# A change to a kernel

A Trainium2 kernel in raw Bass. Each change is traced through the code before it is run; then its result is given, and at the end why.

## The inputs

From the reference program:

~~~python
kernel_name = 'mk_xattn_ffn_d1_seqx_r4_190d19'
~~~

The reference program's inputs, by name, type and shape:

~~~text
x: float32 [16, 256, 256]
ctx_1024: float32 [16, 256, 256]
L0_xattn_Wq: float32 [256, 16, 64]
L0_xattn_bq: float32 [16, 64]
L0_xattn_Wk: float32 [256, 16, 64]
L0_xattn_bk: float32 [16, 64]
L0_xattn_Wv: float32 [256, 16, 64]
L0_xattn_bv: float32 [16, 64]
L0_xattn_Wo: float32 [16, 64, 256]
L0_xattn_bo: float32 [256]
L0_ffn_wq: float32 [256, 256]
L0_ffn_bq: float32 [256]
L0_ffn_wk: float32 [256, 256]
L0_ffn_bk: float32 [256]
L0_ffn_wv: float32 [256, 256]
L0_ffn_bv: float32 [256]
L0_ffn_wo: float32 [256, 256]
L0_ffn_bo: float32 [256]
L0_ffn_ln1_g: float32 [256]
L0_ffn_ln1_b: float32 [256]
L0_ffn_ln2_g: float32 [256]
L0_ffn_ln2_b: float32 [256]
L0_ffn_wr: float32 [256, 8]
L0_ffn_w1: float32 [8, 256, 1024]
L0_ffn_b1: float32 [8, 1024]
L0_ffn_w2: float32 [8, 1024, 256]
L0_ffn_b2: float32 [8, 256]
~~~

## The kernel

This version passes the check below. Parts that the changes do not touch are left out, as marked.

~~~python
from contextlib import ExitStack
import concourse.bass as bass
from concourse import mybir
F32 = mybir.dt.float32
F32R = mybir.dt.float32r
BF16 = mybir.dt.bfloat16
I32 = mybir.dt.int32
U32 = mybir.dt.uint32
ALU = mybir.AluOpType
ACT = mybir.ActivationFunctionType
AX_X = mybir.AxisListType.X
P = 128
# ... lines 13 to 15 left out
def xattn_moe(nc, x, ctx, Wq, bq, Wk, bk, Wv, bv, Wo, bo, swq, sbq, swk, sbk, swv, sbv, swo, sbo,
              g1, b1n, g2, b2n, wr, w1, b1, w2, b2, out):
    B, S, D = x.shape
    _, H, HD = Wq.shape
    E, _, F = w1.shape
    T = B * S
    C = -(-T // 4)
    KD, TT = D // P, S // P
# ... lines 24 to 26 left out
    FT = F // P
# ... lines 28 to 30 left out
    SPARE = 256
    n2_d = nc.dram_tensor("n2_rows", (T, D), F32).ap()
# ... lines 33 to 39 stand in the diff
            return whole.enter_context(nc.semaphore(name))
        def psum(name):
            return whole.enter_context(nc.psum_tensor(name, [P, 512], F32))
        def keep(name, shape, dt=F32):
            return whole.enter_context(nc.sbuf_tensor(name, shape, dt))
# ... lines 45 to 47 left out
        Dn = [psum(f"dense{k}") for k in range(2)]
        ident = keep("ident", [P, P])
        macc = keep("mask_totals", [P, 16], BF16)
        ones_b = keep("ones_b", [P, P], BF16)
# ... lines 52 to 57 stand in the diff
        def pair(name, shape):
            return sa(name + "_hi", shape, F32R), sa(name + "_lo", shape, F32R)
# ... lines 60 to 73 left out
        OY = sa("self_out_T", [P, 2, S])
# ... lines 75 to 84 left out
        wrs = sa("wrs", [P, KD, E])
        nm = sa("neg_max", [P, TT, H])
# ... lines 87 to 93 stand in the diff
        st = sa("ln_st", [P, TT, 6])
        zs, xs = ((st, sa(f"mv_{n}", [P, TT, 2]), rs) for n, rs in (("z_n1", rs_zn), ("x_n2", rs_xn)))
        stats = {"z": zs, "n1": zs, "x": xs, "n2": xs}
        R = sa("route", [P, TT, 16])
        mr = sa("masked_ranks", [P, TT, 2, E])
        eq, m1 = mr[:, 0, :, :], mr[:, 1, :, :]
# ... lines 100 to 114 stand in the diff
        XTf = sc("XTf", [P, KD, 256])
        XT = [(sc(f"XTh{k}", [P, KD, 256], F32R), sc(f"XTl{k}", [P, KD, 256], F32R)) for k in range(2)]
        hid = [sc(f"hid{k}", [P, 2, 256]) for k in range(2)]
        HT_ = [(sc(f"Hh{k}", [P, FT, 256], F32R), sc(f"Hl{k}", [P, FT, 256], F32R)) for k in range(2)]
        ys = [sc(f"ys{k}", [P, 2, D]) for k in range(2)]
        idx = [sc(f"idx{k}", [P, 2, 3], U32) for k in range(8)]
# ... lines 121 to 130 stand in the diff
        gate_at = sc("gate_at", [P, NI])
        ex = sc("ex", [P, NT, E])
# ... lines 133 to 135 left out
        ld_w = [sem(f"ld_wt{k}") for k in range(3)]
# ... lines 137 to 144 stand in the diff
        rs_link = {n: sem(f"rs_link_{n}") for n in ("x", "z", "n1", "n2")}
        bn_link = {n: sem(f"bn_link_{n}") for n in ("x", "z", "n1", "n2")}
        ln_done = {n: sem(f"ln_{n}") for n in ("x", "z", "n1", "n2")}
        dense_full, dense_hi, dense_free = ([sem(f"dense{k}_{n}") for k in range(2)] for n in ("full", "hi", "free"))
# ... lines 149 to 158 left out
        st_base, st_n2, st_r = sem("st_base"), sem("st_n2"), sem("st_r")
        qk_stored = [[sem(f"stored_{n}{t}") for t in range(KD)] for n in "qk"]
        qk_placed = [[sem(f"placed_{n}{t}") for t in range(KD)] for n in "qk"]
        shift_placed = sem("shift_placed")
# ... lines 163 to 169 stand in the diff
            return buf.rearrange("p (k n) -> p k n", k=KD)
# ... lines 171 to 185 left out
        def first(b, n=1):
            return isinstance(b, int) and b < n
        def hold(eng, s, value):
            eng.wait_ge(s, value)
            if not isinstance(value, int):
                eng.nop(nofuse=True)
        class Chain:
            def __init__(self, eng, s, per, b, done=0):
                self.eng, self.s, self.at, self.per, self.n = eng, s, b * per, per, done
            def __call__(self, ins):
                self.n += 1
                ins.then_inc(self.s, 1)
                self.eng.wait_ge(self.s, self.at + self.n)
            def done(self):
                assert self.n == self.per, self.n
        LOOP, LOOP_END = 4, B - 3
        def iterations(eng, body):
            for i in range(LOOP):
                body(i)
            with eng.Fori(LOOP, LOOP_END) as i:
# ... lines 206 to 211 stand in the diff
            def __init__(self, order):
# ... lines 213 to 236 left out
        def dense(job):
            return Dn[dbank[job]]
        def is_full(job, i):
            return dense_full[dbank[job]], D_USE[dbank[job]].upto(job, i)
# ... lines 241 to 312 left out
        def pe_X1(pe, i, t):
# ... lines 314 to 321 left out
            for q in range(TT):
                at = slice(q * P, (q + 1) * P)
# ... lines 324 to 456 left out
        def pe_P3aT(pe, i):
# ... lines 458 to 461 left out
            pe_transpose_in(pe, O2, dense("P3aT")).then_inc(dense_full[dbank["P3aT"]], 1)
# ... lines 463 to 468 left out
        def pe_P3bT(pe, i):
# ... lines 470 to 473 left out
            pe_transpose_in(pe, n2, dense("P3bT")).then_inc(dense_full[dbank["P3bT"]], 1)
        def pe_logits(pe, i):
# ... lines 476 to 479 left out
            for t in range(TT):
                for k in range(KD):
# ... lines 482 to 496 stand in the diff
            pe.matmul(o[:, 16:32], ones_b[:, :], mm[0], start=False, stop=False)
            last = pe.matmul(o[:, 16:32], ones_b[:, :], macc[:, :], start=False, stop=True)
            last.then_inc(dense_full[dbank["ranks"]], 1)
        def pe_biases(pe):
# ... lines 501 to 505 left out
            for t in range(KD):
# ... lines 507 to 515 stand in the diff
            "xt_ready", "relu_done", "h_hi", "h_ready", "y_ready"))
# ... lines 517 to 520 left out
        gate_gathered = [[sem(f"gate_gathered{k}_{q}") for q in range(2)] for k in range(2)]
# ... lines 522 to 529 stand in the diff
        TB, MB, YB = Sp[0], [Sp[1], Sn[0], Sn[1], Op[0]], [Op[1], Dn[0]]
# ... lines 531 to 545 left out
        def c_M1(pe, j, k):
            g, e2 = j * 8 + k, k // 4
            if k % 4 == 0:
                pe.wait_ge(we_lo, (j * 2 + e2 + 1) * 2)
# ... lines 550 to 559 left out
        def c_M2(pe, j, k):
            g, e2, r = j * 8 + k, (k // 4) % 2, k % 2
# ... lines 562 to 570 left out
        def _(pe):
# ... lines 572 to 670 left out
            for k in range(2):
# ... lines 672 to 680 stand in the diff
                    if k < 7 or not (isinstance(j, int) and j == NG // 8 - 1):
# ... lines 682 to 688 left out
        def _(act):
# ... lines 690 to 695 left out
            def T(i, n):
# ... lines 697 to 699 left out
                act.wait_ge(*is_full(job, i))
                act.activation((zT, cT)[n][0], bank(dense(job)), ACT.Copy).then_inc(dense_hi[dbank[job]], 1)
            def q(i, n):
# ... lines 703 to 705 left out
                act.wait_ge(*is_full(job, i))
# ... lines 707 to 710 left out
            def v(i, n, half):
# ... lines 712 to 714 left out
                act.wait_ge(*is_full(job, i))
# ... lines 716 to 718 left out
            def neg_y(i):
# ... lines 720 to 728 stand in the diff
                if not has(b):
# ... lines 730 to 742 left out
            def xt_out(i, p):
# ... lines 744 to 747 left out
                act.activation(PT[:, 0, :], Sp[0][:, :], ACT.Copy).then_inc(scoresT_free[0], 1)
            def ot(i, p):
# ... lines 750 to 752 left out
                act.activation(OT[:, p, :], Op[0][:, 0:S], ACT.Copy).then_inc(ot_ready, 1)
# ... lines 754 to 766 left out
            def P3bT(i):
                if not has(i - 3):
                    return
                act.wait_ge(*is_full("P3bT", i))
                affine("P3bT", g2c, b2c).then_inc(dense_free[dbank["P3bT"]], 1)
            def P2T(i):
                if not has(i - 1):
                    return
                act.wait_ge(*is_full("P2T", i))
                affine("P2T", g1c, b1c).then_inc(dense_free[dbank["P2T"]], 1)
            def P2(i, job):
                if not has(i - 1):
                    return
                act.wait_ge(*is_full(job, i))
                if job == "P2v":
                    act.activation(Vs[:, :, :, 0:SD], dense(job)[:, :].rearrange("p (t h r) -> p t h r", t=TT, r=SD),
                                   ACT.Copy).then_inc(dense_free[dbank[job]], 1)
# ... lines 784 to 792 left out
            def P3aT(i):
                if not has(i - 2):
# ... lines 795 to 800 stand in the diff
            split_hi([1])
# ... lines 802 to 809 left out
            q(-1, 2)
# ... lines 811 to 816 stand in the diff
                T(i, 0)
# ... lines 818 to 858 left out
                x_exp(i, 0)
# ... lines 860 to 874 stand in the diff
                if not (first(j) and k == 0):
# ... lines 876 to 880 left out
            def relu(j, k):
# ... lines 882 to 884 left out
                for c in range(5):
                    if c < 4:
                        act.wait_ge(m1_full, g * 4 + c + 1)
# ... lines 888 to 893 left out
                    if c:
                        act.wait_ge(relu_done, g * 4 + c)
                        if c == 1 and not (first(j) and k < 2):
# ... lines 897 to 904 stand in the diff
            act.wait_ge(exb_in, 2)
# ... lines 906 to 915 left out
        def _(dve):
            def f32(ap):
                return ap.bitcast(F32)
# ... lines 919 to 1031 left out
            def ynorm(i, g):
# ... lines 1033 to 1043 left out
                dve.tensor_tensor(O2[:, :, g * 4 * SD:(g + 1) * 4 * SD].rearrange("p q (a c) -> p q a c", a=4),
                                  o[:, :, :, 0:SD], r.unsqueeze(3).to_broadcast([P, TT, 4, SD]),
                                  ALU.mult).then_inc(dense_free[dbank[job]], 1)
            def XO_add(i):
# ... lines 1048 to 1050 left out
                dve.wait_ge(*is_full("XOm", i))
# ... lines 1052 to 1063 left out
            def z1_add(i):
# ... lines 1065 to 1067 left out
                dve.wait_ge(*is_full("P3am", i))
# ... lines 1069 to 1072 left out
            def over(ap, n=TT):
                return ap.unsqueeze(2).to_broadcast([P, n, E])
# ... lines 1075 to 1081 stand in the diff
                    if not first(b):
# ... lines 1083 to 1101 left out
                       .then_inc(masks_ready, 1)
# ... lines 1103 to 1112 stand in the diff
                                           ALU.add))
                    dve.tensor_tensor(macc[:, :], macc[:, :], M[:, 1, :, :].rearrange("p a e -> p (a e)"), ALU.add)\
                       .then_inc(macc_ready, 1)
                    dve.wait_ge(*is_free("ranks", b + 3))
                    link(dve.tensor_reduce(R[:, :, 8:10], mr[:, :, :, :], AX_X, ALU.add))
                elif part == 1:
                    link(dve.tensor_scalar(slot[:, :, :], R[:, :, 10:12], -float(C), float(E * C), ALU.mult, ALU.add))
                    link(dve.tensor_tensor(slot[:, :, 0], slot[:, :, 0], R[:, :, 8], ALU.add))
                    link(dve.scalar_tensor_tensor(slot[:, :, 1], slot[:, :, 1], float(C - 1), R[:, :, 9],
                                                  ALU.add, ALU.subtract))
# ... lines 1123 to 1134 stand in the diff
            T_lo(-1, 0)
            T_lo(-1, 1)
# ... lines 1137 to 1144 stand in the diff
            k(-1, 0)
# ... lines 1146 to 1151 left out
            k(-1, 2)
# ... lines 1153 to 1158 stand in the diff
                x_max(i, 2)
                if first(i):
                    dve.wait_ge(bias_full, 1)
                    dve.tensor_tensor(bo_r[:, :], Op[1][:, 0:D], bo_r[:, :], ALU.add)
                    dve.tensor_tensor(sbo_r[:, :], Op[1][:, D:2 * D], sbo_r[:, :], ALU.add).then_inc(bias_ready, 1)
# ... lines 1164 to 1221 left out
                y_max(i, 6)
# ... lines 1223 to 1252 stand in the diff
                r1, r2, f1, f2, v1, v2 = (Rv[:, :, c] for c in range(8, 14))
                dve.tensor_tensor(ex[:, :, :], Rv[:, :, 0:E], over(v1, NT), ALU.subtract).then_inc(exb_in, 1)
                dve.tensor_tensor(bb[2][:, :], v2, v1, ALU.subtract).then_inc(exb_in, 1)
# ... lines 1256 to 1269 left out
                dve.scalar_tensor_tensor(gate[:, :, 1], bb[5][:, :], KEEP, bb[7][:, :], ALU.mult, ALU.mult)\
# ... lines 1271 to 1283 stand in the diff
                if not (first(j) and k < 2):
                    dve.wait_ge(m1_full, (g - 1) * 4)
                dve.tensor_copy(XT[r][0][:, :, :], XTf[:, :, :]).then_inc(xt_hi, 1)
                dve.wait_ge(xt_hi, g + 1)
                dve.tensor_tensor(XT[r][1][:, :, :], XTf[:, :, :], f32(XT[r][0][:, :, :]),
                                  ALU.subtract).then_inc(xt_ready, 1)
            def hid_lo(j, k):
                g = j * 8 + k
                for c in range(4):
                    dve.wait_ge(h_hi, g * 4 + c + 1)
                    o = slice(2 * c, 2 * c + 2)
                    dve.tensor_tensor(HT_[k % 2][1][:, o, :], hid[c % 2][:, :, :], f32(HT_[k % 2][0][:, o, :]),
                                      ALU.subtract).then_inc(h_ready, 1)
            def y_out(j, k):
                g, r, e2 = j * 8 + k, k % 2, (k // 4) % 2
                dve.wait_ge(m2_full, g + 1)
                if not (first(j) and k < 2):
                    dve.wait_ge(y_added[r], (j * 4 + (k - r) // 2) * 32)
                if k % 4 == 0:
                    dve.wait_ge(ld_b2[e2], (j + (k // 8)) * 16 + 16)
                dve.tensor_tensor(ys[r][:, :, :], bank(YB[r]), b2e[e2][:, :].unsqueeze(1).to_broadcast([P, 2, D]),
                                  ALU.add).then_inc(y_sum, 1)
                dve.wait_ge(y_sum, g + 1)
                for q in range(2):
# ... lines 1308 to 1314 stand in the diff
                for k in range(8):
# ... lines 1316 to 1325 left out
        def _(pool):
            n = [0]
            def link(ins):
                n[0] += 1
                ins.then_inc(pool_link, 1)
                hold(pool, pool_link, n[0])
            link(pool.memset(ident[:, :], 0.0))
            link(pool.affine_select(out=ident[:, :], in_=ident[:, :], compare_op=ALU.not_equal, fill=1.0, base=0,
                                    pattern=[[-1, P]], channel_multiplier=1))
            pool.memset(neghalf[:, :], -0.5).then_inc(pool_consts, 1)
            pool.wait_ge(pool_consts, 1)
            def rsqrt(name, b):
                _, mv, rs = stats[name]
                hold(pool, mv_done[name], b + 1)
                pool.tensor_scalar(rs[:, :], mv[:, :, 1], EPS, None, ALU.add).then_inc(rs_link[name], 1)
# ... lines 1341 to 1346 left out
            link(pool.affine_select(out=upper[:, :], in_=upper[:, :], compare_op=ALU.is_gt, fill=0.0, base=0,
                                    pattern=[[1, P]], channel_multiplier=-1))
            link(pool.memset(ones_b[:, :], 1.0))
            pool.memset(macc[:, :], 0.0).then_inc(macc_ready, 1)
            link(pool.memset(Vs[:, :, :, :], 1.0))
# ... lines 1352 to 1378 stand in the diff
                hold(pool, ld_r, b * 16 + 16)
                if first(b):
                    hold(pool, bias_ready, 1)
                pool.tensor_tensor(xb[:, :, :], xb[:, :, :], both(bo_r), ALU.add).then_inc(xb_ready, 1)
            def base(b):
# ... lines 1384 to 1387 left out
                pool.tensor_tensor(xk[:, :, :], zk[:, :, :], xk[:, :, :], ALU.add).then_inc(base_ready, 1)
            def keep_copies(b):
# ... lines 1390 to 1397 left out
                pool.tensor_tensor(zk[:, :, :], z[:, :, :], both(sbo_r), ALU.add).then_inc(zk_ready, 1)
# ... lines 1399 to 1411 left out
            def body(i):
# ... lines 1413 to 1416 left out
                norm_p(i, 4)
# ... lines 1418 to 1424 stand in the diff
                keep_copies(i - 1)
# ... lines 1426 to 1428 left out
            rsqrt("x", 1)
# ... lines 1430 to 1444 stand in the diff
                    hold(pool, cx_full, g - 3)
                if not first(j):
                    hold(pool, y_added[k % 2], (j * 4 + k // 2 - 3) * 32)
                pool.tensor_copy(idx[k][:, :, :], ids_all[:, bass.ds(j * 16 + 2 * k, 2), :]).then_inc(idx_copied, 1)
                hold(pool, idx_copied, g + 1)
                for q in range(2):
                    pool.indirect_dma_start(Xg[r][:, q, :], None, n2_d,
                                            bass.IndirectOffsetOnAxis(idx[k][:, q, 0:1], 0),
                                            bounds_check=T - 1, oob_is_err=False).then_inc(gath[r][q], 16)
            def gather_gate(j, k):
                for q in range(2):
                    pool.indirect_dma_start(slot_gate[k % 4][:, q:q + 1], None, gates_d,
                                            bass.IndirectOffsetOnAxis(idx[k][:, q, 1:2], 0),
                                            bounds_check=2 * T - 1, oob_is_err=False).then_inc(gate_gathered[k % 2][q], 16)
            def add_y(j, k):
                g, r = j * 8 + k, k % 2
                hold(pool, y_ready, g + 1)
                if not (first(j) and k == 0):
                    hold(pool, y_added[1 - r], (j * 4 + (k + 1) // 2) * 32)
# ... lines 1464 to 1469 stand in the diff
            hold(pool, gates_stored, 16)
# ... lines 1471 to 1488 left out
        def _(sp):
# ... lines 1490 to 1521 left out
            load_weights([2])
# ... lines 1523 to 1534 stand in the diff
                sp.wait_ge(scores_free[0], S_USE[0].upto("negy", i))
# ... lines 1536 to 1560 left out
            def body(i):
                place_shifts(i)
                if has(i + 2):
                    sp.wait_ge(*is_full("T1", i))
# ... lines 1565 to 1568 left out
                if has(i - 3):
                    sp.wait_ge(slots_ready, i - 2)
# ... lines 1571 to 1573 left out
                if has(i - 2):
                    sp.wait_ge(base_ready, i - 1)
                    sp.dma_start(tokens(out[0:T, :], i - 2), xk[:, :, :]).then_inc(st_base, 16)
# ... lines 1577 to 1579 left out
                if has(i - 2):
                    sp.wait_ge(ln_done["n2"], i - 1)
                    sp.dma_start(tokens(n2_d, i - 2), n2[:, :, :]).then_inc(st_n2, 16)
                if has(i):
# ... lines 1584 to 1610 stand in the diff
                    .then_inc(ld_b1[e2], 16)
# ... lines 1612 to 1622 stand in the diff
                        load_expert(j * 2 + 2 + k // 4, k // 4)
# ... lines 1624 to 1630 left out
def kernel(**inputs):
# ... lines 1632 to 1636 left out
    for name in _INS:
        a = np.ascontiguousarray(inputs[name])
        arrays[f"in_{name}"] = a
        args.append(nc.dram_tensor(f"in_{name}", a.shape, mybir.dt.from_np(a.dtype), kind="ExternalInput").ap())
# ... lines 1641 to 1646 left out
~~~

## The check

Each version is built for the chip and then run in the instruction-level simulator with its race detector on. The run must end, and the outputs must be finite and agree with the reference within bounds. A version can fail by a data race, a semaphore race, a deadlock, NaN or inf, wrong values, a read of memory that it has not written, or a refusal by the build. The simulator fills memory that was never written with NaN and refuses most reads of bytes that still belong to an earlier tile.

## Change 1, to the kernel above

~~~diff
--- before.py
+++ after.py
@@ -33,7 +33,6 @@
     gates_d = nc.dram_tensor("gate_rows", (T * 2, 1), F32).ap()
     route_d = nc.dram_tensor("route_rows", (B, P, TT * 16), F32).ap()
     qk_d = [nc.dram_tensor(f"self_{n}_rows", (H, 3, SD, S), F32).ap() for n in "qk"]
-    slot_d = [nc.dram_tensor(f"slot_tokens_{j}", (E * C, 1), I32).ap() for j in range(2)]
     whole = ExitStack()
     with whole:
         def sem(name):
@@ -52,6 +51,9 @@
         upper = keep("upper_b", [P, P], BF16)
         desc = keep("desc", [P, E])
         g2c, b2c = keep("g2c", [P, KD]), keep("b2c", [P, KD])
+        NI = E * C // P
+        count_up, slot_pos, spare_id = keep("count_up", [P, P]), keep("slot_pos", [P, NI]), keep("spare_id", [P, NI])
+        slot_ids = keep("slot_ids", [P, 2, NI])
         part_a = ExitStack()
         def sa(name, shape, dt=F32):
             return part_a.enter_context(nc.sbuf_tensor(name, shape, dt))
@@ -87,7 +89,6 @@
         nmy = sa("self_neg_max", [P, TT, H])
         bvc, sbvc = nmy[:, 0, 0:HT], nmy[:, 0, HT:HT + KD]
         my = OY[:, 1, :]
-        spare_ids, no_ids = (OY[:, k, 0:E * C // P].bitcast(I32) for k in range(2))
         by_tile = sa("by_tile", [P, 4, TT])
         neghalf, tok_f, rs_zn, rs_xn = (by_tile[:, k, :] for k in range(4))
         den, rcx, rcy = sa("den", [P, 2, 4]), sa("rcx", [P, 2, 4]), sa("rcy", [P, TT * 4])
@@ -100,15 +101,18 @@
         L2 = sa("L2", [P, TT, E])
         M = sa("masks", [P, TT, 2, E], BF16)
         slot, oob = L2[:, :, 0:2], L2[:, :, 2:4]
-        slot_u = sa("slot_u", [P, TT, 2], U32)
-        tok_i = sa("tok_i", [P, TT], I32)
+        slot_u = sa("slot_u", [P, TT, 2], I32)
+        slot_lohi, slot_at = sa("slot_lohi", [P, 2, TT, 2], I32), sa("slot_at", [P, 2, TT, 2])
+        hot_lo, hot_hi = sa("hot_lo", [P, TT, 2, P]), sa("hot_hi", [P, TT, 2, NI])
         part_a.close()
         part_c = ExitStack()
         def sc(name, shape, dt=F32):
             return part_c.enter_context(nc.sbuf_tensor(name, shape, dt))
         w1s, w2s = sc("w1s", [P, KD, F]), sc("w2s", [P, FT, D])
-        W1 = [(sc(f"W1h{k}", [P, KD, F], F32R), sc(f"W1l{k}", [P, KD, F], F32R)) for k in range(2)]
-        W2 = [(sc(f"W2h{k}", [P, FT, D], F32R), sc(f"W2l{k}", [P, FT, D], F32R)) for k in range(2)]
+        W1, W2 = [], []
+        for k in range(2):
+            W1.append((sc(f"W1h{k}", [P, KD, F], F32R), sc(f"W1l{k}", [P, KD, F], F32R)))
+            W2.append((sc(f"W2h{k}", [P, FT, D], F32R), sc(f"W2l{k}", [P, FT, D], F32R)))
         b1e = [sc(f"b1e{k}", [P, FT]) for k in range(2)]
         b2e = [sc(f"b2e{k}", [P, D]) for k in range(2)]
         Xg = [sc(f"Xg{k}", [P, 2, D]) for k in range(4)]
@@ -121,10 +125,7 @@
         slot_gate = [sc(f"slot_gate{k}", [P, 2]) for k in range(4)]
         NT = T // P
         Ra = sc("route_all", [P, B, TT, 16])
-        NI = E * C // P
-        tabs, tabf = sc("tabs", [NI, 2, P], I32), sc("tabf", [NI, 2, P])
-        spos_i, spos = sc("spos_i", [NI, P], I32), sc("spos", [NI, P])
-        own_e, cnt_own = sc("own_e", [NI, E]), sc("cnt_own", [NI, 1])
+        first_own, ids_f, ids_m = (sc(n, [P, NI]) for n in ("first_own", "ids_f", "ids_m"))
         cnt = sc("cnt", [P, 2 * E])
         ids_all = sc("ids_all", [P, NI, 3], U32)
         ids_i, gate_row = (sc(n, [P, NI], I32) for n in ("ids_i", "gate_row"))
@@ -137,8 +138,7 @@
         ld_small, ld_x, ld_c, ld_r = sem("ld_small"), sem("ld_x"), sem("ld_c"), sem("ld_r")
         w_hi, w_lo = sem("w_hi"), sem("w_lo")
         pool_consts, pool_rest = sem("pool_consts"), sem("pool_rest")
-        zeroed = [sem("table0_zeroed"), sem("table1_spare")]
-        spare_zeroed, spare_ready = sem("spare_zeroed"), sem("spare_ready")
+        spare_zeroed = sem("spare_zeroed")
         bias_full, bias_ready = sem("bias_full"), sem("bias_ready")
         mv_done = {n: sem(f"mv_{n}") for n in ("x", "z", "n1", "n2")}
         rs_done = {n: sem(f"rs_{n}") for n in ("x", "z", "n1", "n2")}
@@ -163,7 +163,6 @@
         ld_self = sem("ld_self")
         route_link, masks_ready, macc_ready = sem("route_link"), sem("masks_ready"), sem("macc_ready")
         slots_ready = sem("slots_ready")
-        scattered = sem("scattered")
         def split(src, w):
             return [(src, w[0], w[1])]
         def wide(buf):
@@ -206,6 +205,8 @@
                 body(i)
             for i in range(LOOP_END, B + 3):
                 body(i)
+        def is_late(i):
+            return isinstance(i, int) and i == B
         def has(b):
             return not isinstance(b, int) or 0 <= b < B
         class Uses:
@@ -482,15 +483,24 @@
                     last = pe.matmul(dense("logits")[:, t * E:(t + 1) * E], tf[:, k, t * P:(t + 1) * P], wrs[:, k, :],
                                      start=k == 0, stop=k == KD - 1)
             last.then_inc(dense_full[dbank["logits"]], 1)
+        def pe_slots(pe, o):
+            for a in range(2):
+                for t in range(TT):
+                    last = pe.matmul(o[:, a * NI:(a + 1) * NI], hot_lo[:, t, a, :], hot_hi[:, t, a, :],
+                                     start=t == 0, stop=t == TT - 1)
+            return last
         def pe_ranks(pe, i):
             b = i - 3
             if not has(b):
                 return
             wait_dense(pe, "ranks", i)
+            o = dense("ranks")
+            if has(b - 1):
+                pe.wait_ge(slots_ready, b)
+                pe_slots(pe, o[:, P:P + 2 * NI])
             pe.wait_ge(masks_ready, b + 1)
             pe.wait_ge(macc_ready, b + 1)
             mm = [M[:, t, :, :].rearrange("p a e -> p (a e)") for t in range(TT)]
-            o = dense("ranks")
             pe.matmul(o[:, 0:16], upper[:, :], mm[0], start=True, stop=False)
             pe.matmul(o[:, 0:16], ones_b[:, :], macc[:, :], start=False, stop=True)
             pe.matmul(o[:, 16:32], upper[:, :], mm[1], start=True, stop=False)
@@ -507,9 +517,8 @@
                 last = pe.matmul(Op[1][:, D:2 * D], sbvc[:, t:t + 1].to_broadcast([P, P]), swos[:, t, :],
                                  start=t == 0, stop=t == KD - 1)
             last.then_inc(bias_full, 1)
-        cnt_full, idsT_full = sem("cnt_full"), sem("idsT_full")
-        xt_hi, pool_link, pool_b2, ld_tab2 = (sem(n) for n in (
-            "xt_hi", "pool_link", "pool_b2", "ld_tab2"))
+        cnt_full, slots_full = sem("cnt_full"), sem("slots_full")
+        xt_hi, pool_link = sem("xt_hi"), sem("pool_link")
         ld_b1, ld_b2 = [sem(f"ld_b1_{k}") for k in range(2)], [sem(f"ld_b2_{k}") for k in range(2)]
         cx_full, m1_full, m2_full = sem("cx_full"), sem("m1_full"), sem("m2_full")
         xt_ready, relu_done, h_hi, h_ready, y_ready = (sem(n) for n in (
@@ -522,8 +531,8 @@
         ld_w1, ld_w2 = sem("ld_w1"), sem("ld_w2")
         we_hi, we_lo = sem("we_hi"), sem("we_lo")
         y_added = [sem(f"y_added{k}") for k in range(2)]
-        b_link, ids_sel, ids_ready, pool_b = sem("b_link"), sem("ids_sel"), sem("ids_ready"), sem("pool_b")
-        ld_route, ld_tab = sem("ld_route"), sem("ld_tab")
+        b_link, ids_ready = sem("b_link"), sem("ids_ready")
+        ld_route = sem("ld_route")
         exb_in, exb = sem("exb_in"), sem("exb")
         gates_ready = sem("gates_ready")
         NG = E * C // 256
@@ -672,9 +681,8 @@
                 pe.wait_ge(dense_free[k], D_USE[k].total())
             pe.wait_ge(macc_ready, B + 1)
             pe.matmul(Dn[1][:, 0:16], ones_b[:, :], macc[:, :], start=True, stop=True).then_inc(cnt_full, 1)
-            pe.wait_ge(ids_sel, 1)
-            pe.transpose(Dn[0][:, 0:NI], tabf[:, 0, :], ident[0:NI, 0:NI])
-            pe.transpose(Dn[0][:, NI:2 * NI], tabf[:, 1, :], ident[0:NI, 0:NI]).then_inc(idsT_full, 1)
+            pe.wait_ge(slots_ready, B)
+            pe_slots(pe, Dn[0][:, 0:2 * NI]).then_inc(slots_full, 1)
             c_T(pe, 0, 0)
             def body_c(j):
                 for k in range(8):
@@ -720,9 +728,6 @@
                 if not has(i - 2):
                     return
                 act.wait_ge(negy_full, i - 1)
-                if first(i - 2):
-                    for s in zeroed:
-                        act.wait_ge(s, 16)
                 act.activation(my[0:H, :].bitcast(F32R), Sn[0][0:H, 0:S], ACT.Copy).then_inc(scores_free[0], 1)
             def x_exp(i, t):
                 b = x1_batch(i, t)
@@ -795,6 +800,15 @@
                     return
                 act.wait_ge(*is_full("P3aT", i))
                 act.activation(O2T[:, :, :], bank(dense("P3aT")), ACT.Copy).then_inc(dense_free[dbank["P3aT"]], 1)
+            def weights(e, e2):
+                act.wait_ge(ld_w1, e * 16 + 16)
+                if not first(e, 2):
+                    act.wait_ge(m1_full, (e - 1) * 16)
+                act.activation(W1[e2][0][:, :, :], w1s[:, :, :], ACT.Copy).then_inc(we_hi, 1)
+                act.wait_ge(ld_w2, e * 16 + 16)
+                if not first(e, 2):
+                    act.wait_ge(m2_full, (e - 1) * 4)
+                act.activation(W2[e2][0][:, :, :], w2s[:, :, :], ACT.Copy).then_inc(we_hi, 1)
             split_hi([0])
             T(-1, 0)
             T(-1, 1)
@@ -811,6 +825,8 @@
             v(-1, 1, 0)
             q(-1, 3)
             def body(i):
+                if is_late(i - 1):
+                    weights(0, 0)
                 P3bT(i)
                 v(i, 0, 1)
                 neg_y(i)
@@ -860,15 +876,6 @@
                 ot(i, 7)
                 x_exp(i, 1)
             iterations(act, body)
-            def weights(e, e2):
-                act.wait_ge(ld_w1, e * 16 + 16)
-                if not first(e, 2):
-                    act.wait_ge(m1_full, (e - 1) * 16)
-                act.activation(W1[e2][0][:, :, :], w1s[:, :, :], ACT.Copy).then_inc(we_hi, 1)
-                act.wait_ge(ld_w2, e * 16 + 16)
-                if not first(e, 2):
-                    act.wait_ge(m2_full, (e - 1) * 4)
-                act.activation(W2[e2][0][:, :, :], w2s[:, :, :], ACT.Copy).then_inc(we_hi, 1)
             def xtf(j, k):
                 g = j * 8 + k
                 act.wait_ge(cx_full, g + 1)
@@ -897,8 +904,6 @@
                             act.wait_ge(m2_full, g - 1)
                         act.activation(HT_[k % 2][0][:, 2 * c - 2:2 * c, :], hid[(c - 1) % 2][:, :, :],
                                        ACT.Copy).then_inc(h_hi, 1)
-            act.wait_ge(ids_ready, 1)
-            weights(0, 0)
             xtf(0, 0)
             act.wait_ge(exb_in, 1)
             act.activation(ex[:, :, :], ex[:, :, :], ACT.Exp).then_inc(exb, 1)
@@ -1075,7 +1080,7 @@
             def router(b, part):
                 if not has(b):
                     return
-                link = Chain(dve, route_link, 20, b, 3 * part)
+                link = Chain(dve, route_link, 21, b, 3 * part)
                 L = R[:, :, 0:E]
                 if part == 0:
                     dve.wait_ge(*is_full("logits", b + 3))
@@ -1103,10 +1108,13 @@
             def ranks(b, part):
                 if not has(b):
                     return
-                link = Chain(dve, route_link, 20, b, (11, 13, 16)[part])
+                link = Chain(dve, route_link, 21, b, (11, 13, 16)[part])
                 if part == 0:
                     dve.wait_ge(*is_full("ranks", b + 3))
                     dve.wait_ge(masks_ready, b + 1)
+                    if has(b - 1):
+                        dve.tensor_tensor(slot_ids[:, :, :], slot_ids[:, :, :],
+                                          dense("ranks")[:, P:P + 2 * NI].rearrange("p (a n) -> p a n", a=2), ALU.add)
                     dve.tensor_tensor(mr[:, :, :, :], dense("ranks")[:, 0:32].rearrange("p (t a e) -> p t a e", t=TT, a=2),
                                       M[:, :, :, :], ALU.mult).then_inc(dense_free[dbank["ranks"]], 1)
                     link(dve.tensor_tensor(macc[:, :], macc[:, :], M[:, 0, :, :].rearrange("p a e -> p (a e)"),
@@ -1123,12 +1131,26 @@
                 else:
                     link(dve.tensor_scalar(oob[:, :, :], R[:, :, 8:10], float(C), FAR, ALU.is_ge, ALU.mult))
                     link(dve.tensor_tensor(slot[:, :, :], slot[:, :, :], oob[:, :, :], ALU.add))
-                    if not first(b):
-                        dve.wait_ge(scattered, b * 64)
-                    link(dve.tensor_copy(tok_i[:, :], tok_f[:, :]))
-                    link(dve.tensor_scalar(tok_f[:, :], tok_f[:, :], float(S), None, ALU.add))
-                    dve.tensor_copy(slot_u[:, :, :], slot[:, :, :]).then_inc(slots_ready, 1)
+                    link(dve.tensor_copy(slot_u[:, :, :], slot[:, :, :]))
+                    dve.tensor_scalar(slot_lohi[:, 0, :, :], slot_u[:, :, :], P - 1, None, ALU.bitwise_and)
+                    link(dve.tensor_scalar(slot_lohi[:, 1, :, :], slot_u[:, :, :], 7, None, ALU.logical_shift_right))
+                    link(dve.tensor_copy(slot_at[:, :, :, :], slot_lohi[:, :, :, :]))
+                    for t in range(TT):
+                        for a in range(2):
+                            dve.tensor_scalar(hot_lo[:, t, a, :], count_up[:, :], slot_at[:, 0, t, a:a + 1], None, ALU.is_equal)
+                            last = dve.tensor_scalar(hot_hi[:, t, a, :], count_up[:, 0:NI], slot_at[:, 1, t, a:a + 1],
+                                                     tok_f[:, t:t + 1], ALU.is_equal, ALU.mult)
+                    last.then_inc(slots_ready, 1)
+                    dve.wait_ge(slots_ready, b + 1)
+                    dve.tensor_scalar(tok_f[:, :], tok_f[:, :], float(S), None, ALU.add)
                     link.done()
+            def weights(e, e2):
+                dve.wait_ge(we_hi, e * 2 + 1)
+                dve.tensor_tensor(W1[e2][1][:, :, :], w1s[:, :, :], f32(W1[e2][0][:, :, :]),
+                                  ALU.subtract).then_inc(we_lo, 1)
+                dve.wait_ge(we_hi, e * 2 + 2)
+                dve.tensor_tensor(W2[e2][1][:, :, :], w2s[:, :, :], f32(W2[e2][0][:, :, :]),
+                                  ALU.subtract).then_inc(we_lo, 1)
             lnx_stats(0)
             lnx_apply(0)
             split_lo([0])
@@ -1137,8 +1159,6 @@
             split_lo([1])
             dve.wait_ge(ld_small, 16 * SMALL)
             dve.wait_ge(pool_rest, 1)
-            dve.tensor_scalar(spare_ids, spare_ids, SPARE - 1, T, ALU.bitwise_and, ALU.bitwise_or)\
-               .then_inc(spare_ready, 1)
             dve.tensor_scalar(bqc[:, :], bqc[:, :], XS, None, ALU.mult).then_inc(bq_scaled, 1)
             dve.wait_ge(bq_scaled, 1)
             lnx_stats(1)
@@ -1153,6 +1173,8 @@
             x_rec(-1, 1)
             k(-1, 3)
             def body(i):
+                if is_late(i - 1):
+                    weights(0, 0)
                 xt_out(i, 0, (0, 1))
                 lnz_stats(i - 1)
                 T_lo(i, 0)
@@ -1223,30 +1245,27 @@
                 XO_add(i)
                 y_max(i, 7)
             iterations(dve, body)
-            link = Chain(dve, b_link, 27, 0)
-            dve.wait_ge(ld_tab, 16)
-            dve.wait_ge(ld_tab2, 16)
-            dve.wait_ge(pool_b, 3)
+            link = Chain(dve, b_link, 25, 0)
             dve.wait_ge(cnt_full, 1)
             link(dve.tensor_copy(cnt[:, :], Dn[1][:, 0:16]))
-            link(dve.tensor_copy(tabf[:, :, :], tabs[:, :, :]))
-            link(dve.tensor_scalar(spos_i[:, :], spos_i[:, :], C - 1, None, ALU.bitwise_and))
-            link(dve.tensor_copy(spos[:, :], spos_i[:, :]))
-            link(dve.tensor_tensor(own_e[:, :], own_e[:, :], cnt[0:NI, 0:E], ALU.mult))
-            link(dve.tensor_reduce(cnt_own[:, :], own_e[:, :], AX_X, ALU.add))
-            link(dve.tensor_scalar(spos[:, :], spos[:, :], cnt_own[:, 0:1], None, ALU.is_lt))
-            link(dve.tensor_tensor(tabf[:, 0, :], tabf[:, 0, :], tabf[:, 1, :], ALU.subtract))
-            link(dve.tensor_tensor(tabf[:, 0, :], tabf[:, 0, :], spos[:, :], ALU.mult))
-            link(dve.tensor_tensor(tabf[:, 0, :], tabf[:, 0, :], tabf[:, 1, :], ALU.add))
-            dve.tensor_scalar(tabf[:, 1, :], spos[:, :], -1.0, 1.0, ALU.mult, ALU.add).then_inc(ids_sel, 1)
-            dve.wait_ge(idsT_full, 1)
-            dve.tensor_scalar(ids_all[:, :, 0], Dn[0][:, 0:NI], float(T - 1), None, ALU.min)
-            link(dve.tensor_scalar(ids_i[:, :], Dn[0][:, 0:NI], float(T - 1), None, ALU.min))
+            link(dve.tensor_tensor(first_own[:, :].rearrange("p (e c) -> p e c", e=E),
+                                   slot_pos[:, :].rearrange("p (e c) -> p e c", e=E), over(cnt[:, 0:E], E), ALU.is_lt))
+            dve.wait_ge(slots_full, 1)
+            link(dve.tensor_tensor(slot_ids[:, :, :], slot_ids[:, :, :],
+                                   Dn[0][:, 0:2 * NI].rearrange("p (a n) -> p a n", a=2), ALU.add))
+            link(dve.tensor_tensor(ids_f[:, :], slot_ids[:, 0, :], slot_ids[:, 1, :], ALU.subtract))
+            link(dve.tensor_tensor(ids_f[:, :], ids_f[:, :], first_own[:, :], ALU.mult))
+            link(dve.tensor_tensor(ids_f[:, :], ids_f[:, :], slot_ids[:, 1, :], ALU.add))
+            link(dve.scalar_tensor_tensor(ids_m[:, :], ids_f[:, :], 0.0, spare_id[:, :], ALU.is_equal, ALU.mult))
+            link(dve.scalar_tensor_tensor(ids_f[:, :], ids_f[:, :], -1.0, ids_m[:, :], ALU.add, ALU.add))
+            dve.tensor_scalar(ids_all[:, :, 0], ids_f[:, :], float(T - 1), None, ALU.min)
+            link(dve.tensor_scalar(ids_i[:, :], ids_f[:, :], float(T - 1), None, ALU.min))
             link(dve.tensor_scalar(gate_row[:, :], ids_i[:, :], P - 1, 6, ALU.bitwise_and, ALU.logical_shift_left))
             link(dve.tensor_scalar(ids_i[:, :], ids_i[:, :], 7, 1, ALU.logical_shift_right, ALU.logical_shift_left))
             link(dve.tensor_tensor(gate_at[:, :], gate_row[:, :], ids_i[:, :], ALU.add))
-            dve.tensor_copy(ids_all[:, :, 2], Dn[0][:, 0:NI])
-            dve.tensor_tensor(ids_all[:, :, 1], gate_at[:, :], Dn[0][:, NI:2 * NI], ALU.add).then_inc(ids_ready, 1)
+            link(dve.tensor_tensor(gate_at[:, :], gate_at[:, :], first_own[:, :], ALU.subtract))
+            dve.tensor_copy(ids_all[:, :, 2], ids_f[:, :])
+            dve.tensor_scalar(ids_all[:, :, 1], gate_at[:, :], 1.0, None, ALU.add).then_inc(ids_ready, 1)
             def gates():
                 dve.wait_ge(ld_route, 16)
                 Rv = Ra[:, :, :, :].rearrange("p b t c -> p (b t) c")
@@ -1271,13 +1290,6 @@
                    .then_inc(gates_ready, 1)
                 link.per = link.n
                 link.done()
-            def weights(e, e2):
-                dve.wait_ge(we_hi, e * 2 + 1)
-                dve.tensor_tensor(W1[e2][1][:, :, :], w1s[:, :, :], f32(W1[e2][0][:, :, :]),
-                                  ALU.subtract).then_inc(we_lo, 1)
-                dve.wait_ge(we_hi, e * 2 + 2)
-                dve.tensor_tensor(W2[e2][1][:, :, :], w2s[:, :, :], f32(W2[e2][0][:, :, :]),
-                                  ALU.subtract).then_inc(we_lo, 1)
             def xt_split(j, k):
                 g, r = j * 8 + k, k % 2
                 dve.wait_ge(xtf_ready, g + 1)
@@ -1308,7 +1320,6 @@
                     dve.wait_ge(gate_gathered[r][q], (j * 4 + (k - r) // 2) * 16 + 16)
                     last = dve.tensor_scalar(ys[r][:, q, :], ys[r][:, q, :], slot_gate[k % 4][:, q:q + 1], None, ALU.mult)
                 last.then_inc(y_ready, 1)
-            weights(0, 0)
             xt_split(0, 0)
             gates()
             def body_c(j):
@@ -1352,27 +1363,21 @@
             few = nm[:, 0, 0:E].bitcast(I32)
             link(pool.iota(few, pattern=[[-1, E]], base=E, channel_multiplier=0))
             link(pool.tensor_copy(desc[:, :], few))
-            link(pool.memset(OY[:, 1, 0:E * C // P], 0.0))
-            link(pool.iota(tok_i[:, :], pattern=[[P, TT]], base=0, channel_multiplier=1))
-            link(pool.tensor_copy(tok_f[:, :], tok_i[:, :]))
+            some = slot_ids[:, :, :].rearrange("p a n -> p (a n)").bitcast(I32)
+            link(pool.iota(some[:, 0:TT], pattern=[[P, TT]], base=1, channel_multiplier=1))
+            link(pool.tensor_copy(tok_f[:, :], some[:, 0:TT]))
+            link(pool.iota(some, pattern=[[1, P]], base=0, channel_multiplier=0))
+            link(pool.tensor_copy(count_up[:, :], some))
+            link(pool.iota(some[:, 0:NI], pattern=[[0, E], [P, C // P]], base=0, channel_multiplier=1))
+            link(pool.tensor_copy(slot_pos[:, :], some[:, 0:NI]))
+            link(pool.iota(some[:, 0:NI], pattern=[[0, NI * P // SPARE], [P, SPARE // P]], base=T + 1, channel_multiplier=1))
+            link(pool.tensor_copy(spare_id[:, :], some[:, 0:NI]))
+            link(pool.memset(slot_ids[:, :, :], 0.0))
             link(pool.memset(O2[:, :, :], 0.0))
-            link(pool.iota(spare_ids, pattern=[[1, E * C // P]], base=0, channel_multiplier=E * C // P))
             for s in range(2):
                 link(pool.memset(SK[64 * s + 32:64 * s + 64, :, :].bitcast(F32), 1.0))
             pool.memset(R[:, :, :], 0.0).then_inc(pool_rest, 1)
             pool.wait_ge(ld_small, 16 * SMALL)
-            def scatter(b):
-                if not has(b):
-                    return
-                hold(pool, slots_ready, b + 1)
-                if first(b):
-                    for s in zeroed:
-                        hold(pool, s, 16)
-                for t in range(TT):
-                    for a in range(2):
-                        pool.indirect_dma_start(slot_d[a], bass.IndirectOffsetOnAxis(slot_u[:, t, a:a + 1], 0),
-                                                tok_i[:, t:t + 1], None, bounds_check=E * C - 1,
-                                                oob_is_err=False).then_inc(scattered, 16)
             def xb_bias(b):
                 if not has(b):
                     return
@@ -1418,7 +1423,6 @@
                 rs("x", i + 2)
                 norm_p(i, 5)
                 norm_p(i, 6)
-                scatter(i - 3)
                 norm_p(i, 7)
                 rs("n2", i - 2)
                 base(i - 2)
@@ -1430,15 +1434,6 @@
             norm_p(-1, 0)
             norm_p(-1, 1)
             iterations(pool, body)
-            hold(pool, ld_tab, 16)
-            pool.iota(spos_i[:, :], pattern=[[1, P]], base=0, channel_multiplier=P).then_inc(pool_b, 1)
-            pool.memset(own_e[:, :], 1.0).then_inc(pool_b2, 1)
-            hold(pool, pool_b2, 1)
-            pool.affine_select(out=own_e[:, :], in_=own_e[:, :], compare_op=ALU.is_ge, fill=0.0, base=0,
-                               pattern=[[-(C // P), E]], channel_multiplier=1).then_inc(pool_b2, 1)
-            hold(pool, pool_b2, 2)
-            pool.affine_select(out=own_e[:, :], in_=own_e[:, :], compare_op=ALU.is_ge, fill=0.0, base=C // P - 1,
-                               pattern=[[C // P, E]], channel_multiplier=-1).then_inc(pool_b, 2)
             def gather_x(j, k):
                 g, r = j * 8 + k, k % 4
                 if not (first(j) and k < 4):
@@ -1464,6 +1459,7 @@
                 for q in range(2):
                     pool.indirect_dma_start(out, bass.IndirectOffsetOnAxis(idx[k][:, q, 2:3], 0), ys[r][:, q, :], None,
                                             compute_op=ALU.add).then_inc(y_added[r], 16)
+            hold(pool, st_n2, B * 16)
             hold(pool, ids_ready, 1)
             for k in range(3):
                 gather_x(0, k)
@@ -1523,12 +1519,19 @@
             sp.wait_ge(ln_done["x"], 1)
             load_x(1)
             sp.wait_ge(pool_rest, 1)
-            sp.wait_ge(spare_ready, 1)
-            for a, ids in enumerate((no_ids, spare_ids)):
-                sp.dma_start(slot_d[a].rearrange("(p c) a -> p (c a)", p=P), ids).then_inc(zeroed[a], 16)
             sp.dma_start(out[T:T + SPARE, :].rearrange("(t p) d -> p t d", p=P), O2[:, :, :]).then_inc(spare_zeroed, 16)
             for dst, src in ((Wos, Wo.rearrange("h d n -> (h d) n")), (swqs, swq), (swks, swk), (swvs, swv), (swos, swo)):
                 sp.dma_start(dst[:, :, :], by_row(src)).then_inc(ld_self, 16)
+            def at(a, e, pattern):
+                return a[bass.ds(e, 1)].rearrange(pattern, p=P) if not isinstance(e, int) else \
+                    a[e:e + 1].rearrange(pattern, p=P)
+            def load_w(e):
+                if not first(e):
+                    sp.wait_ge(we_lo, e * 2 - 1)
+                sp.dma_start(w1s[:, :, :], at(w1, e, "a (k p) f -> p (a k) f")).then_inc(ld_w1, 16)
+                if not first(e):
+                    sp.wait_ge(we_lo, e * 2)
+                sp.dma_start(w2s[:, :, :], at(w2, e, "a (f p) d -> p (a f) d")).then_inc(ld_w2, 16)
             def place_shifts(i):
                 if not has(i - 2):
                     return
@@ -1584,27 +1587,18 @@
                     if has(i - 1):
                         sp.wait_ge(xk_ready, i)
                     load_r(i)
+                if is_late(i):
+                    sp.wait_ge(*is_full("v11", B - 1))
+                    load_w(0)
             body(-1)
             iterations(sp, body)
             for s in (st_base, st_n2, st_r):
                 sp.wait_ge(s, B * 16)
-            sp.wait_ge(scattered, B * 64)
             sp.wait_ge(cnt_full, 1)
-            for a in range(2):
-                sp.dma_start(tabs[:, a, :], slot_d[a].rearrange("(n p) a -> n (p a)", p=P))\
-                    .then_inc((ld_tab, ld_tab2)[a], 16)
+            sp.wait_ge(slots_full, 1)
             sp.dma_start(Ra[:, :, :, :].rearrange("p b t c -> p b (t c)"),
                          route_d.rearrange("b p c -> p b c")).then_inc(ld_route, 16)
-            def at(a, e, pattern):
-                return a[bass.ds(e, 1)].rearrange(pattern, p=P) if not isinstance(e, int) else \
-                    a[e:e + 1].rearrange(pattern, p=P)
-            def load_expert(e, e2):
-                if not first(e):
-                    sp.wait_ge(we_lo, e * 2 - 1)
-                sp.dma_start(w1s[:, :, :], at(w1, e, "a (k p) f -> p (a k) f")).then_inc(ld_w1, 16)
-                if not first(e):
-                    sp.wait_ge(we_lo, e * 2)
-                sp.dma_start(w2s[:, :, :], at(w2, e, "a (f p) d -> p (a f) d")).then_inc(ld_w2, 16)
+            def load_b(e, e2):
                 if not first(e, 2):
                     sp.wait_ge(y_ready, (e - 1) * 4)
                 sp.dma_start(b1e[e2][:, :], at(b1, e, "a (f p) -> p (a f)"), allow_slow_non_contiguous=True)\
@@ -1612,11 +1606,15 @@
                 sp.dma_start(b2e[e2][:, :], (b2[e] if isinstance(e, int) else
                                              b2[bass.ds(e, 1), :].rearrange("a d -> (a d)")).partition_broadcast(P))\
                     .then_inc(ld_b2[e2], 16)
-            load_expert(0, 0)
-            load_expert(1, 1)
+            def load_expert(e, e2):
+                load_w(e)
+                load_b(e, e2)
+            load_b(0, 0)
+            load_b(1, 1)
             sp.wait_ge(gates_ready, 1)
             sp.dma_start(gates_d.rearrange("(p c) a -> p (c a)", p=P), gate[:, :, :].rearrange("p c j -> p (c j)"))\
                 .then_inc(gates_stored, 16)
+            load_w(1)
             def body_c(j):
                 for k in range(8):
                     if k % 4 == 2 and not (isinstance(j, int) and j == NG // 8 - 1):
~~~

### Trace

1. Hunks in order.
 - `slot_d` goes; `count_up`, `slot_pos`, `spare_id`, `slot_ids` enter the kept space.
 - `spare_ids`/`no_ids` (views of `OY`) go. `slot_u` turns I32, `tok_i` goes; `slot_lohi`, `slot_at`, `hot_lo`, `hot_hi` join part A.
 - `W1`/`W2` are allocated expert by expert. `tabs`, `tabf`, `spos*`, `own_e`, `cnt_own` give way to `first_own`, `ids_f`, `ids_m`.
 - Semaphores `zeroed`, `spare_ready`, `scattered`, `ids_sel`, `idsT_full`, `pool_b*`, `ld_tab*` go; `slots_full` enters.
 - PE gains `pe_slots` in the ranks bank and, at the end, in `Dn[0]`.
 - ACT and DVE run `weights(0, 0)` in trip B+1; SP runs `load_w(0)` at the end of trip B.
 - DVE router/ranks chain 20 to 21, new one-hot code; the id block is rewritten.
 - Pool setup, scatter and tail change, with a new `hold(pool, st_n2, B * 16)`. SP splits `load_expert`.

2. Sizes. `some` is `[P, 2*NI]` and is copied whole into `count_up` `[P, 128]`, so 2·NI = 128 and NI = 64. Then E·C = 8192, T = 4096, C = 1024, and with S = 256, B = 16. KD = 2 and D = 256; `HT_` filled in four pairs gives FT = 8, F = 1024. The pattern `[[0, E], [P, C // P]]` is 8 × 8 = 64 columns, and `[[0, 32], [P, 2]]` is 64 as well. `over(cnt[:, 0:E], E)` is [P, 8, 8] against `(e c)` = 8 × 8. Shapes agree.

3. Setup on Pool. `some` is written by an iota and copied out four times, each under `link`, which holds until completion, and finally `link(pool.memset(slot_ids..., 0.0))`. All precede `pool_rest`, which DVE awaits. `count_up`, `slot_pos`, `spare_id`, `tok_f`, `slot_ids` are therefore written before their first reads. `tok_f` starts at token + 1, so zero can mean empty.

4. Chain counts. Part 0 links 2 (11 to 13), part 1 links 3 (to 16), part 2 links oob, slot add, `slot_u`, second `slot_lohi`, `slot_at`: 5, to 21. `link.done()` asserts 21 and holds. The `b_link` constant falls by 2 while 14 printed links become 13. With `b` = 0, `at` is 0, and `link.per = link.n` precedes `done`, so the constant is never tested.

5. One-hot construction. The low seven bits and the bits above land in `slot_lohi`, converted into `slot_at`. The first `slot_lohi` write has no increment, but the second follows it and is awaited before the copy. `hot_hi` uses two `[P, 1]` scalars of the same dtype, both fp32; the Trainium skill's vector engine page requires the same dtype. An overflowing slot has FAR added; FAR's definition is left out, but it was already beyond `bounds_check=E * C - 1`, so its high part exceeds 63 unless the int32 conversion misbehaves.

6. PE slots. For b = 0, `has(-1)` is false. For b = 1 PE waits `slots_ready` ≥ 1, which batch 0 raises after its last `hot_hi`. For b = 15 it waits 15; the tail waits 16. Could PE wait on something DVE does only later? `masks_ready` b+1 comes from router(b), whose chain starts at 21·b, after all 21 links of b−1. The part-2 tail follows those links without depending on PE, so no cycle appears.

7. Accumulation flags. `pe_slots` runs a = 0, t = 0, 1 and closes, then a = 1. The groups lie at columns 128..191 and 192..255 of a 512-column bank. The Trainium skill's PSUM page says a starting matmul clears bits over the whole bank but leaves data. Every slots group is complete before the next start, and ranks groups follow, so sums survive. DVE reads 128..255 and then 0..31 before the `dense_free` increment on the second read.

8. Overwriting the one-hots. Batch b's part 2 rewrites `hot_lo`. Part 0 of b waited `is_full("ranks", b + 3)`, raised by the last matmul, after `pe_slots`; matmuls complete in order. `tok_f` is advanced only after `dve.wait_ge(slots_ready, b + 1)`. Both hazards close there.

9. Id arithmetic. A first-choice slot gives `slot_ids[:, 0]`; otherwise `slot_ids[:, 1]`; an empty one gives 0, and then 0 − 1 + (T + 1 + p + 128·(n mod 2)) = T + p or T + 128 + p, within SPARE = 256. Indices in one scatter are distinct. The gate column is `gate_at − first_own + 1`, equal to the old `gate_at` plus (1 − own). All values stay below 2^24.

10. Early weights. Trip B+1 is an integer trip, since the tail covers B−3..B+2. SP issues `load_w(0)` after `is_full("v11", B - 1)`; ACT waits `ld_w1` 16, DVE waits `we_hi`. The bytes written are w1s 8 KiB, w2s 8 KiB and four 8 KiB buffers, 48 KiB at the head of part A. The reordered `W1`/`W2` loop makes those six contiguous. The buffers beneath stand in the left-out lines 60 to 73, so their death cannot be read. Could SP in trip B wait on DVE work of trip B+1? It waits `ln_done["n2"]` = B−1 and `base_ready` = B−1, and Pool runs `rs("n2", i - 2)` and `base(i - 2)` inside body i. The DVE lines printed at the head of its body show no such work, so a cycle is not visible.

11. Removed ordering. Formerly DVE waited `ld_tab`, which followed all of `st_base`, `st_n2`, `st_r`. Now it writes `cnt` and `first_own` after `cnt_full` alone, and Pool writes `idx` and `Xg` after `st_n2` and `ids_ready`. Can these bytes belong to `xk`, `n2` or `R`, whose last stores may be in flight? `cnt` lies about 143 KiB into part C and `Xg` about 82 KiB. `R` and the one-hots come late in part A; positions of `xk` and `n2` are left out. This is an open place, not a shown fault. The DRAM side is closed: gathers follow `st_n2` = B·16, and `add_y` needs `y_ready`, whose `y_out` waits `ld_b2`, issued after SP's `st_base` wait.

12. Tail order. `load_w(1)` follows `gates_ready`; gates need `ld_route` and ACT's exponent, and ACT reaches that after `xtf(0, 0)`, fed by gather and PE. None needs expert 1's weights. `load_w(1)` waits `we_lo` ≥ 1 and 2, already met. No cycle.

13. Space. Part A and kept space grow about 4.6 KiB together (hot_lo 2 KiB, hot_hi 1 KiB, kept tables 1.5 KiB); the total cannot be formed.

14. Weighing. Counts, values, flags and printed waits agree. The riskiest accesses are the part C writes over part A before all last stores are awaited (step 11) and the 48 KiB of early weights (step 10); a race there would come first if addresses overlap. The early weights are closed by `sp.wait_ge(*is_full("v11", B - 1))` as far as printed lines reach. The forecast is a pass, with a data race as the main alternative.

Verdict before the run: it passes the check (chance of passing: 66 in 100).

### Result

The version passed the check. It also gave the right result on a Trainium2 chip.

## Why change 1 passed

A near version failed with a data race:

~~~text
RaceCondition: Single-core race (core 0)
READ(n2_rows) without proper synchronization with prior op WRITE(n2_rows) that updates st_n2 to 256, but this READ only waited on st_n2 >= 240. Both are SDMA packets (numbered per (queue, engine) ring, over the whole run, in the order their producers registered them): prior is packets on HWDGE queue of SP (qSPDynamicHW) engines 0,1,2,3,4,5,6,7,8,9,10,11,12,13,14,15 (#468 on engine 0); current is packet #3 on SWDGE queue 0 (qPoolDynamic) engine 0: different DMA queues, and nothing but a waited semaphore orders packets across queues. Remedy: wait the earlier DMA's semaphore before issuing the la [cut]
[cut]
~~~

From that version to this one (the hunks that bear on the fault; 13 others are left out):

~~~diff
--- before.py
+++ after.py
@@ -1457,4 +1460,5 @@
                     pool.indirect_dma_start(out, bass.IndirectOffsetOnAxis(idx[k][:, q, 2:3], 0), ys[r][:, q, :], None,
                                             compute_op=ALU.add).then_inc(y_added[r], 16)
+            hold(pool, st_n2, B * 16)
             hold(pool, ids_ready, 1)
             for k in range(3):
~~~

The easiest break was the first gather of `n2_rows`. Before the change, SP waited `st_n2` at `B * 16`, then loaded `tabs`; DVE waited `ld_tab` and `ld_tab2` before it could raise `ids_ready`. Once the table loads are gone, `ids_ready` rests on `cnt_full` and `slots_full`, neither of which follows the last store of `n2_rows`. SP's own wait for `st_n2` now reaches Pool only through `hold(pool, gates_stored, 16)`, after the first three `gather_x` calls.

The near version shows this: the read on `qPoolDynamic` "only waited on st_n2 >= 240", while the prior write on `qSPDynamicHW` brings it to 256. With B = 16 that is 15 stores awaited and the sixteenth still open. Likely the 240 comes through reuse of the store's source in the loop; that wait is not printed.

The line that differs and matters is `hold(pool, st_n2, B * 16)`, which makes Pool wait 256 before `gather_x(0, k)`. The rule comes from the message and the Trainium skill's DMA page: across DMA queues, only a waited completion semaphore orders one DMA after another. The early `load_w(0)` waits `is_full("v11", B - 1)`; it writes 16 KiB of the early weights' 48 KiB, and the buffers under them begin in left-out lines, so the clean run, not the print, closes that overlap.

The trace in hindsight. The forecast was right. Step 11 decided it: it saw that the `ld_tab` wait had carried the store order and closed the DRAM side with "gathers follow `st_n2` = B·16", which is 256. Step 14 named the SBUF overlays as riskiest and did not name this gather, though the near version broke there. Steps 10 and 11 rested on left-out lines for the buffers under the early weights, `cnt` and `Xg`; step 5 on the unseen FAR; step 13 formed no total. The clean run settles these doubts for the checker, and the build took the space.

To carry over. When a DRAM round trip is replaced by on-chip work, list every store whose completion its waits also carried to other queues, and check that each later DMA reader of those rows waits the full count itself or is still behind it through a chain of waits.
